# A change to a kernel

A Trainium2 kernel in raw Bass. Each change is traced through the code before it is run; then its result is given, and at the end why.

## The inputs

The reference program's inputs, by name, type and shape:

~~~text
x: float32 [16, 128, 128]
cond_256: float32 [16, 32]
fside_BxS_0: float32 [16, 128]
L0_cond_norm_w: float32 [128, 32]
L0_cond_up_w: float32 [1024, 128]
L0_cond_down_w: float32 [128, 512]
L1_cond_W_t1: float32 [128, 32]
L1_cond_b_t1: float32 [128]
L1_cond_W_t2: float32 [128, 128]
L1_cond_b_t2: float32 [128]
L1_cond_W_c: float32 [768, 128]
L1_cond_b_c: float32 [768]
L1_cond_W_qkv: float32 [384, 128]
L1_cond_b_qkv: float32 [384]
L1_cond_W_o: float32 [128, 128]
L1_cond_b_o: float32 [128]
L1_cond_W_f1: float32 [512, 128]
L1_cond_b_f1: float32 [512]
L1_cond_W_f2: float32 [128, 512]
L1_cond_b_f2: float32 [128]
L2_cond_weight: float32 [128]
L2_cond_bias: float32 [128]
L2_cond_lin_w: float32 [128, 32]
L2_cond_lin_b: float32 [128]
L3_cond_Wd: float32 [128, 128]
L3_cond_bd: float32 [128]
L3_cond_Wu: float32 [128, 128]
L3_cond_bu: float32 [128]
L3_cond_Wdd: float32 [16384, 32]
L3_cond_bdd: float32 [16384]
L3_cond_Wdu: float32 [16384, 32]
L3_cond_bdu: float32 [16384]
~~~

## The kernel

This version passes the check below. Parts that the changes do not touch are left out, as marked.

~~~python
from contextlib import ExitStack
import concourse.bass as bass
from concourse import mybir
ALU = mybir.AluOpType
ACT = mybir.ActivationFunctionType
F32 = mybir.dt.float32
BF16 = mybir.dt.bfloat16
F16 = mybir.dt.float16
AX_X = mybir.AxisListType.X
B = 16
P = 128
D = 128
FF = 512
NF = FF // D
CD = 32
NH = 16
DH = D // NH
GROUP = 4
FAST = (6, 2)
WIDE = (4, 4)
ROW = 64
NCH = NH // 2
NPROD = 6
NROW = NPROD * DH
NROWM = NROW + 3
HB = NH // 2
VW = DH + 2
VN = 128
VPAD = -(-VN // VW) - 1
QD = 32 // 8
ROUND16 = 1536.0
ROUND32 = 12582912.0
SM_SCALE = float(DH) ** -0.5
UP, QKV, WO, WF1, WF2 = 0, 1024, 1408, 1536, 2048
WC, WT2, WD, WU, BDD, BDU, VEC = 2560, 3328, 3456, 3584, 3712, 3840, 3968
NW = 4096
DW_BANK = (3, 4, 5, 6, 3, 4, 1, 2)
STAT_PARTS = (slice(0, 12), slice(12, B))
R_FSIDE, R_BT1, R_BT2, R_BC, R_BO, R_BF1, R_BF2, R_L2W, R_L2B, R_LINB, R_BD, NVEC = (
    0, 16, 17, 18, 24, 25, 29, 30, 31, 32, 33, 34)
G1, B1, G2, B2, A1, A2 = range(6)
def build_program(nc, t_in, out):
    ctx = ExitStack()
    with ctx:
        def sb(name, shape, dt=F32):
            return ctx.enter_context(nc.sbuf_tensor(name, shape, dt))
        def sem(name):
            return ctx.enter_context(nc.semaphore(name))
        bank = [ctx.enter_context(nc.psum_tensor(f"bank{i}", [P, 512], F32)) for i in range(3)]
        s_banks = ctx.enter_context(nc.psum_tensor("s_banks", [P, 2, 512], F32))
        st_banks = ctx.enter_context(nc.psum_tensor("st_banks", [P, 2, 512], F32))
        bank7 = ctx.enter_context(nc.psum_tensor("bank7", [P, 512], F32))
        bk = [bank[0][:, :], bank[1][:, :], bank[2][:, :], s_banks[:, 0, :], s_banks[:, 1, :],
              st_banks[:, 0, :], st_banks[:, 1, :], bank7[:, :]]
# ... lines 55 to 80 left out
        bfa2 = sb("bfa2", [P, B])
        w2 = sb("w2", [P, 1])
        c2 = sb("c2", [P, 2, B])
        bqkv = sb("bqkv", [P, 3 * D])
        bu_row = sb("bu_row", [P, D])
# ... lines 86 to 89 left out
        hl_blocks = sb("hl_blocks", [P, 4, B])
        wd_b = sb("wd_b", [P, B, D])
        wu_b = sb("wu_b", [P, B, D])
        wd_base = sb("wd_base", [P, D])
        wu_base = sb("wu_base", [P, D])
        x = sb("x", [P, B, D])
        x1 = sb("x1", [P, B, D])
# ... lines 97 to 139 left out
        xn3 = sb("xn3", [P, 2, D])
        outT = sb("outT", [P, 2, D])
        wd_now = sb("wd_now", [P, 2, D])
        wu_now = sb("wu_now", [P, 2, D])
        dT = sb("dT", [P, D])
        stack32 = stack[:, :, :, :, :].bitcast(F32)
        names = """ld_up ld_down ld_w ld_vec ld_cond ld_wdd ld_wdu ld_bias out_written ident_ready const_ready
            ident16_ready natT_done upT_ready wts_ready vecT_ready small_done small_ready dsum_ready dtot_done
            wmean_ready wround_ready down16_ready downT_done downT_ready vec1_done scale0_ready z1_ready th1_ready
            s1_ready vec2_done z2_ready th2_ready s2_ready cvec_done cvec_ready aux_ready c2_ready wddt_ready
            hl_ready dw_done dw_ready base_ready ssq_ready ms_ready rinv_ready
            h0_ready hTp_done hT_ready u_done gate_ready hid_ready amax_ready s127_ready qs_ready osc_ready
            hq_ready hqTp_done hqT_ready y_done x1_ready bn1_ready agg_ready var_ready rstd1_ready shift_ready
# ... lines 153 to 155 left out
            xn2_ready h2Tp_done h2T_ready f1_done g2_ready f2_done fT_ready f3_done x3_ready bn3_ready
            mv3_ready ve3_ready rstd3_ready xn3_ready xn3T_done outT_ready wnow_ready dn_done dT_ready up_done
            fin_ready pool_began stack_ready""".split()
        s = {n: sem(n) for n in names}
        s_x = [sem(f"ld_x{g}") for g in range(B // GROUP)]
        def upto(eng, name, n):
            if not isinstance(n, int) or n > 0:
                eng.wait_ge(s[name], n)
        def pipeline(eng, step, lag, first, unroll):
            for t in range(first):
                step(t, t)
            with eng.Fori(0, (B - first) // unroll) as turn:
                for i in range(unroll):
                    step(turn * unroll + (first + i), first + i)
            for t in range(B, B + lag):
                step(t, t)
        def on(t, lo, lag):
            return lo >= lag and not (isinstance(t, int) and t - lag >= B)
        def counted(t):
            return min(t + 1, B) if isinstance(t, int) else t + 1
        def col(ap, t):
            return ap[:, t] if isinstance(t, int) else ap[:, bass.ds(t, 1)]
        def tile(ap, t):
            return ap[:, t, :] if isinstance(t, int) else ap[:, bass.ds(t, 1), :].rearrange("p o d -> p (o d)")
        def pcol(ap, t):
            return ap[:, t:t + 1] if isinstance(t, int) else ap[:, bass.ds(t, 1)]
        def vec(r, n=1):
            return wt[:, VEC + r:VEC + r + n]
        block = ctx.enter_context(nc.Block())
        @block.sync
        def _(sp):
            def rows(a):
                return a.rearrange("(r p) d -> p r d", p=P)
            def nat3(c0, n):
                return nat[:, c0:c0 + n * D].rearrange("p (r d) -> p r d", d=D)
            x_v = t_in["x"].rearrange("b p d -> p b d")
            sp.dma_start(x[:, 0:GROUP, :], x_v[:, 0:GROUP, :]).then_inc(s_x[0], 16)
            sp.dma_start(nat3(UP, 8), rows(t_in["L0_cond_up_w"])).then_inc(s["ld_up"], 16)
            sp.dma_start(down_nat[:, :], t_in["L0_cond_down_w"]).then_inc(s["ld_down"], 16)
            for g in range(1, B // GROUP):
                sp.dma_start(x[:, GROUP * g:GROUP * (g + 1), :], x_v[:, GROUP * g:GROUP * (g + 1), :]).then_inc(s_x[g], 16)
            sp.dma_start(nat3(QKV, 3), rows(t_in["L1_cond_W_qkv"])).then_inc(s["ld_w"], 16)
            sp.dma_start(nat[:, WO:WO + D], t_in["L1_cond_W_o"]).then_inc(s["ld_w"], 16)
            sp.dma_start(nat3(WF1, 4), rows(t_in["L1_cond_W_f1"])).then_inc(s["ld_w"], 16)
            sp.dma_start(nat[:, WF2:WF2 + FF], t_in["L1_cond_W_f2"]).then_inc(s["ld_w"], 16)
            sp.dma_start(nat3(WC, 6), rows(t_in["L1_cond_W_c"])).then_inc(s["ld_w"], 16)
            sp.dma_start(nat[:, WT2:WT2 + D], t_in["L1_cond_W_t2"]).then_inc(s["ld_w"], 16)
            sp.dma_start(nat[:, WD:WD + D], t_in["L3_cond_Wd"]).then_inc(s["ld_w"], 16)
            sp.dma_start(wdd_nat[:, :], t_in["L3_cond_Wdd"].rearrange("(n d) h -> n (d h)", d=D)).then_inc(s["ld_wdd"], 16)
            vrow = nat[:, VEC:VEC + D]
            sp.dma_start(vrow[R_FSIDE:R_FSIDE + B, :], t_in["fside_BxS_0"]).then_inc(s["ld_vec"], 16)
            for r, n, name in ((R_BT1, 1, "L1_cond_b_t1"), (R_BT2, 1, "L1_cond_b_t2"), (R_BC, 6, "L1_cond_b_c"),
                               (R_BO, 1, "L1_cond_b_o"), (R_BF1, 4, "L1_cond_b_f1"), (R_BF2, 1, "L1_cond_b_f2"),
                               (R_L2W, 1, "L2_cond_weight"), (R_L2B, 1, "L2_cond_bias"), (R_LINB, 1, "L2_cond_lin_b"),
                               (R_BD, 1, "L3_cond_bd")):
                sp.dma_start(vrow[r:r + n, :], t_in[name].rearrange("(n d) -> n d", d=D)).then_inc(s["ld_vec"], 16)
            sp.dma_start(nat[:, WU:WU + D], t_in["L3_cond_Wu"]).then_inc(s["ld_vec"], 16)
            sp.dma_start(nat[:, BDD:BDD + D], t_in["L3_cond_bdd"].rearrange("(n d) -> n d", d=D)).then_inc(s["ld_vec"], 16)
            sp.dma_start(nat[:, BDU:BDU + D], t_in["L3_cond_bdu"].rearrange("(n d) -> n d", d=D)).then_inc(s["ld_vec"], 16)
            sp.dma_start(bqkv[:, :], t_in["L1_cond_b_qkv"].rearrange("(o n) -> o n", o=1).broadcast_to([P, 3 * D])
                         ).then_inc(s["ld_bias"], 16)
            sp.dma_start(bu_row[:, :], t_in["L3_cond_bu"].rearrange("(o n) -> o n", o=1).broadcast_to([P, D])
                         ).then_inc(s["ld_bias"], 16)
            sp.dma_start(wdu_nat[:, :], t_in["L3_cond_Wdu"].rearrange("(n d) h -> n (d h)", d=D)).then_inc(s["ld_wdu"], 16)
            out_v = out.rearrange("b p d -> p b d")
            for g in range(B // GROUP):
                sp.wait_ge(s["fin_ready"], GROUP * (g + 1))
                sp.dma_start(out_v[:, 4 * g:4 * g + 4, :], x[:, 4 * g:4 * g + 4, :]).then_inc(s["out_written"], 16)
            sp.wait_ge(s["out_written"], 16 * (B // GROUP))
        @block.gpsimd
        def _(pool):
# ... lines 227 to 241 left out
            def quantise(t, lo):
                if on(t, lo, 2):
                    u = t - 2
                    i = (lo - 2) % 2
                    upto(pool, "hqTp_done", u - 1)
                    pool.wait_ge(s["qs_ready"], u + 1)
                    pool.sem_inc(s["pool_began"], 1)
                    pool.tensor_scalar(hq[:, i, :], hid[:, i, :], qs[:, i:i + 1], ROUND16, ALU.mult, ALU.add
                                       ).then_inc(s["hq_ready"], 1)
            pipeline(pool, quantise, 2, *FAST)
            for n, c in enumerate(STAT_PARTS):
                pool.wait_ge(s["var_ready"], n + 1)
                pool.tensor_tensor(rstd[:, c], vtmp[:, 4, c], neghalf[:, c], ALU.pow).then_inc(s["rstd1_ready"], 1)
                pool.wait_ge(s["rstd1_ready"], n + 1)
                pool.tensor_tensor(shift[:, c], negmean[:, c], rstd[:, c], ALU.mult).then_inc(s["shift_ready"], 1)
            def duplicate(t, lo):
                if on(t, lo, 0):
                    i = lo % 4
                    pool.wait_ge(s["split_ready"], t + 1)
                    pool.sem_inc(s["pool_began"], 1)
                    q, k = stack32[:, i, 0], stack32[:, i, 1]
                    w = DH // 2
                    def at(a, n):
                        return a[:, :, n * w:(n + 1) * w]
                    def twice(a, n):
                        return at(a, n).unsqueeze(2).broadcast_to([P, NH, 2, w])
                    pool.tensor_copy(q[:, :, 3 * w:7 * w].rearrange("p h (r c) -> p h r c", r=2)[:, :, :, 0:w], twice(q, 0))
                    pool.tensor_copy(at(q, 1), at(q, 4))
                    pool.tensor_copy(k[:, :, w:3 * w].rearrange("p h (r c) -> p h r c", r=2), twice(k, 0))
                    pool.tensor_copy(at(k, 3), at(k, 4)).then_inc(s["dup_ready"], 1)
            pipeline(pool, duplicate, 0, *WIDE)
            for n, c in enumerate(STAT_PARTS):
                pool.wait_ge(s["var2_ready"], n + 1)
                pool.tensor_tensor(rstd[:, c], vtmp[:, 4, c], neghalf[:, c], ALU.pow).then_inc(s["rstd2_ready"], 1)
            def adapter(t, lo):
                if on(t, lo, 2):
                    i = (lo - 2) % 2
                    u = t - 2
                    pool.wait_ge(s["ve3_ready"], u + 1)
                    pool.tensor_tensor(rstd3[:, i:i + 1], ve3[:, i:i + 1], neghalf[:, 0:1], ALU.pow
                                       ).then_inc(s["rstd3_ready"], 1)
                if on(t, lo, 4):
                    i = (lo - 4) % 2
                    u = t - 4
                    pool.wait_ge(s["dw_ready"], 8)
                    pool.wait_ge(s["base_ready"], 2)
                    if lo - 4 >= 2:
                        pool.wait_ge(s["up_done"], u - 1)
                    pool.tensor_tensor(wd_now[:, i, :], tile(wd_b, u), wd_base[:, :], ALU.add).then_inc(s["wnow_ready"], 1)
                    pool.tensor_tensor(wu_now[:, i, :], tile(wu_b, u), wu_base[:, :], ALU.add).then_inc(s["wnow_ready"], 1)
            pipeline(pool, adapter, 4, *FAST)
        @block.tensor
        def _(pe):
            pe.wait_ge(s["ident_ready"], 1)
            def turn(b, c0, n=4, rows=P):
                for j in range(n):
                    mm = pe.transpose(bk[b][:, j * D:j * D + rows], nat[0:rows, c0 + j * D:c0 + (j + 1) * D],
                                      ident[0:rows, 0:rows])
                mm.then_inc(s["natT_done"], 1)
            pe.wait_ge(s["ld_cond"], 16 * 4)
            pe.transpose(bk[3][:, 0:B], cond4[:, :, :].rearrange("b q h -> b (q h)"), ident[0:B, 0:B])
            for j, w in enumerate((wt1_nat, normw_nat, linw_nat)):
                mm = pe.transpose(bk[3][0:CD, (j + 1) * D:(j + 2) * D], w[:, :], ident[:, :])
            mm.then_inc(s["small_done"], 1)
            pe.wait_ge(s["ld_up"], 16)
            turn(0, 0)
            turn(1, 512)
            pe.wait_ge(s["small_ready"], 2)
            for j in (1, 0, 2):
                mm = pe.matmul(bk[4][:, j * B:(j + 1) * B], small[:, j, :], condT[0:CD, :], start=True, stop=True)
            mm.then_inc(s["vec1_done"], 1)
            pe.wait_ge(s["dsum_ready"], 1)
            pe.wait_ge(s["const_ready"], 3)
            pe.matmul(bk[2][:, 0:1], ones[:, :], wmean[:, 0:1], start=True, stop=True).then_inc(s["dtot_done"], 1)
            pe.wait_ge(s["ld_w"], 16 * 7)
            turn(6, 1024)
            turn(7, 1536)
# ... lines 319 to 332 left out
            def mlp_a(t, lo):
# ... lines 334 to 371 left out
                if isinstance(t, int) and t == B + 3:
# ... lines 373 to 377 left out
                    mm.then_inc(s["cvec_done"], 1)
            pipeline(pe, mlp_a, 5, *FAST)
            pe.wait_ge(s["hid_ready"], B)
            pe.wait_ge(s["x1_ready"], B)
# ... lines 382 to 387 left out
            def adapter_weights(n):
                w, k = (wdd_t, wdu_t)[n // 4], n % 4
                for j in range(8):
                    mm = pe.matmul(bk[DW_BANK[n]][:, j * 64:(j + 1) * 64],
                                   w[:, :].rearrange("p (a l) -> p l a", l=32)[:, 8 * k + j, :], blocks,
                                   start=True, stop=True)
                mm.then_inc(s["dw_done"], 1)
            def heads(hf):
                for c in range(4):
                    for j in range(2):
                        yield j, c, 4 * hf + c
            def values(u, slot, hf):
                pe.wait_ge(s["probs_ready"], 2 * u + hf + 1)
                v = vaug[:, slot, :, :].rearrange("p h w -> p (h w)")
                for j, c, ch in heads(hf):
                    w = slice((2 * ch + j) * VW, (2 * ch + j) * VW + VN)
                    mm = pe.matmul(bk[7][:, w], probs[:, hf, j, c, :], v[:, w], start=True, stop=True)
                mm.then_inc(s["pv_done"], 1)
            def rows_of(j, n):
                return slice(ROW * j, ROW * j + n)
            def stacked(b, i, which, done):
                for c in range(NCH):
                    mm = pe.transpose(bkb[b][:, c * P:(c + 1) * P],
                                      stack[:, i, which, 2 * c:2 * c + 2, :].rearrange("p h r -> p (h r)"), identb[:, :])
                mm.then_inc(s[done], 1)
            def plain_scores(u, i, hf):
                upto(pe, "max_ready", 2 * u + hf)
                for j, c, ch in heads(hf):
                    r = rows_of(j, NROW)
                    mm = pe.matmul(s_banks[:, j, c * P:(c + 1) * P], qst[r, ch, :], kst[r, i, ch, :],
                                   start=True, stop=True)
                mm.then_inc(s["s_done"], 1)
            def turned_scores(u, i, hf):
                upto(pe, "probs_ready", 2 * u + hf)
                for j, c, ch in heads(hf):
                    r = rows_of(j, NROWM)
                    mm = pe.matmul(st_banks[:, j, c * P:(c + 1) * P], kst[r, i, ch, :], qst2[r, ch, :],
                                   start=True, stop=True)
                mm.then_inc(s["st_done"], 1)
            def attend(t, lo):
# ... lines 428 to 466 left out
                if on(t, lo, 2):
                    if lo == 2:
                        pe.wait_ge(s["dw_ready"], 2)
                    pe.wait_ge(s["kst_ready"], a + 1)
                    pe.wait_ge(s["qst_ready"], a + 1)
# ... lines 472 to 475 left out
                    pe.wait_ge(s["q2_ready"], B)
                    adapter_weights(7)
                if on(t, lo, 4):
                    pe.wait_ge(s["oT_ready"], c + 1)
                    pe.matmul(bk[0][:, 0:P], wt[:, WO:WO + D], oT[:, :], start=True, stop=True).then_inc(s["yp_done"], 1)
                if on(t, lo, 3):
                    if lo == 3:
                        pe.wait_ge(s["dw_ready"], 4)
                    pe.wait_ge(s["q2_ready"], b + 1)
                    turned_scores(b, (lo - 3) % 2, 0)
                if on(t, lo, 4):
                    pe.wait_ge(s["yT_ready"], c + 1)
                    pe.transpose(bk[0][:, 0:P], yT[:, :], ident[:, :]).then_inc(s["y2_done"], 1)
                if on(t, lo, 2):
                    plain_scores(a, (lo - 2) % 2, 1)
                if lo < 2:
                    adapter_weights(2 * lo + 1)
                if on(t, lo, 3):
                    turned_scores(b, (lo - 3) % 2, 1)
                    upto(pe, "o_ready", b)
                    values(b, (lo - 3) % 4, 0)
            pipeline(pe, attend, 4, *WIDE)
            pe.wait_ge(s["probs_ready"], 2 * B)
            pe.wait_ge(s["x2_ready"], B + 1)
            pe.wait_ge(s["dw_ready"], 8)
            def mlp_c(t, lo):
                if on(t, lo, 2):
                    u, i = t - 2, (lo - 2) % 2
                    pe.wait_ge(s["g2_ready"], u + 1)
                    upto(pe, "fT_ready", u)
                    for c in range(NF):
                        mm = pe.matmul(bk[3][:, 0:P], wt[:, WF2 + c * D:WF2 + (c + 1) * D], g2T[:, i, c * P:(c + 1) * P],
                                       start=(c == 0), stop=(c == NF - 1))
                    mm.then_inc(s["f2_done"], 1)
                if on(t, lo, 5):
                    u, i = t - 5, (lo - 5) % 2
                    pe.wait_ge(s["outT_ready"], u + 1)
                    pe.wait_ge(s["wnow_ready"], 2 * u + 2)
                    pe.matmul(bk[6][:, 0:P], wd_now[:, i, :], outT[:, i, :], start=True, stop=True).then_inc(s["dn_done"], 1)
                if on(t, lo, 0):
                    pe.wait_ge(s["xn2_ready"], t + 1)
                    upto(pe, "h2T_ready", t)
                    pe.transpose(bk[0][:, 0:P], xn[:, :], ident[:, :]).then_inc(s["h2Tp_done"], 1)
                if on(t, lo, 1):
                    u, i = t - 1, (lo - 1) % 2
                    pe.wait_ge(s["h2T_ready"], u + 1)
                    if lo - 1 >= 2:
                        pe.wait_ge(s["g2_ready"], u - 1)
                    for c in range(NF):
                        mm = pe.matmul(bk[1 + i][:, c * P:(c + 1) * P], wt[:, WF1 + c * D:WF1 + (c + 1) * D], h2T[:, i, :],
                                       start=True, stop=True)
                    mm.then_inc(s["f1_done"], 1)
                if on(t, lo, 2):
                    u = t - 2
                    pe.wait_ge(s["fT_ready"], u + 1)
                    upto(pe, "x3_ready", u)
                    pe.transpose(bk[4][:, 0:P], fT[:, :], ident[:, :]).then_inc(s["f3_done"], 1)
                if on(t, lo, 4):
                    u, i = t - 4, (lo - 4) % 2
                    pe.wait_ge(s["xn3_ready"], u + 1)
                    upto(pe, "outT_ready", u)
                    pe.transpose(bk[5][:, 0:P], xn3[:, i, :], ident[:, :]).then_inc(s["xn3T_done"], 1)
                if on(t, lo, 5):
                    u, i = t - 5, (lo - 5) % 2
                    pe.wait_ge(s["dT_ready"], u + 1)
                    upto(pe, "fin_ready", u)
                    pe.matmul(bk[7][:, 0:D], dT[:, :], wu_now[:, i, :], start=True, stop=False)
                    pe.matmul(bk[7][:, 0:D], outT[:, i, :], ident[:, :], start=False, stop=True).then_inc(s["up_done"], 1)
            pipeline(pe, mlp_c, 5, *FAST)
        @block.scalar
        def _(act):
            act.dma_start(cond4[:, :, :], t_in["cond_256"].unsqueeze(1).broadcast_to([B, 4, CD])).then_inc(s["ld_cond"], 16)
            act.dma_start(normw_nat[:, :], t_in["L0_cond_norm_w"]).then_inc(s["ld_cond"], 16)
            act.dma_start(wt1_nat[:, :], t_in["L1_cond_W_t1"]).then_inc(s["ld_cond"], 16)
            act.dma_start(linw_nat[:, :], t_in["L2_cond_lin_w"]).then_inc(s["ld_cond"], 16)
            act.wait_ge(s["natT_done"], 2)
            act.copy(wt[:, 512:1024], bk[1]).then_inc(s["upT_ready"], 1)
            act.wait_ge(s["natT_done"], 4)
            act.copy(wt[:, 1536:2048], bk[7]).then_inc(s["wts_ready"], 1)
            act.wait_ge(s["natT_done"], 5)
            act.copy(wt[:, 2048:2560], bk[3]).then_inc(s["wts_ready"], 1)
            act.wait_ge(s["downT_done"], 1)
            act.copy(down_wT[:, :, :].rearrange("p c d -> p (c d)"), bk16[5][:, 0:FF]).then_inc(s["downT_ready"], 1)
            act.wait_ge(s["natT_done"], 6)
            act.copy(wt[:, 2560:3072], bk[2]).then_inc(s["wts_ready"], 1)
            act.wait_ge(s["scale0_ready"], 1)
            def mlp_a(t, lo):
                if on(t, lo, 0):
                    act.wait_ge(s["rinv_ready"], t // GROUP + 1 if isinstance(t, int) else B // GROUP)
                    if lo >= 2:
                        act.wait_ge(s["hTp_done"], t - 1)
                    act.activation(h0[:, lo % 2, :], tile(x, t), ACT.Copy, scale=pcol(rinv, t)).then_inc(s["h0_ready"], 1)
                if on(t, lo, 2):
                    i = (lo - 2) % 2
                    act.wait_ge(s["u_done"], t - 2 + 1)
                    act.activation(gate[:, i, :], bk[3 + i], ACT.Gelu).then_inc(s["gate_ready"], 1)
                if on(t, lo, 0):
                    act.wait_ge(s["hTp_done"], t + 1)
                    act.activation(hT[:, lo % 2, :], bk[0][:, 0:P], ACT.Copy, scale=pcol(scale0, t)).then_inc(s["hT_ready"], 1)
                if on(t, lo, 4):
                    i = (lo - 4) % 2
                    act.wait_ge(s["hqTp_done"], t - 4 + 1)
                    act.activation(hqT[:, i, :], bk16[5][:, 0:FF], ACT.Copy, bias=-ROUND16).then_inc(s["hqT_ready"], 1)
                if isinstance(t, int) and t == B:
                    act.wait_ge(s["natT_done"], 9)
                    act.copy(wt[:, VEC:VEC + NVEC], bk[7][:, 384:384 + NVEC]).then_inc(s["vecT_ready"], 1)
                    act.copy(wt[:, 3584:3968], bk[7][:, 0:384]).then_inc(s["vecT_ready"], 1)
                if isinstance(t, int) and t == B + 1:
                    act.wait_ge(s["z1_ready"], 3)
                    act.wait_ge(s["vecT_ready"], 1)
                    act.activation(z1[:, 1, :], z1[:, 0, :], ACT.Tanh, scale=0.5).then_inc(s["th1_ready"], 1)
                    act.activation(tanb[:, :], z2[:, 1, :], ACT.Tanh, bias=vec(R_LINB)).then_inc(s["th1_ready"], 1)
                if isinstance(t, int) and t == B + 2:
                    act.wait_ge(s["z2_ready"], 1)
                    act.activation(z2[:, 1, :], z2[:, 0, :], ACT.Tanh, scale=0.5).then_inc(s["th2_ready"], 1)
            pipeline(act, mlp_a, 4, *FAST)
            def adapter_out(n):
                act.wait_ge(s["dw_done"], n + 1)
                dst = (wd_b, wu_b)[n // 4][:, :, :].rearrange("p b (q l) -> p l q b", q=4)
                k = n % 4
                act.copy(dst[:, 8 * k:8 * k + 8, :, :], bk[DW_BANK[n]].rearrange("p (l q b) -> p l q b", l=8, q=4)
                         ).then_inc(s["dw_ready"], 1)
            def attend(t, lo):
                b, c = t - 3, t - 4
                if on(t, lo, 0):
# ... lines 601 to 604 left out
                    upto(act, "h1Tp_done", t)
                    act.activation(xn[:, :], tile(x1, t), ACT.Identity, bias=pcol(shift, t), scale=pcol(rstd, t)
                                   ).then_inc(s["xn_ready"], 1)
                if on(t, lo, 2):
                    act.wait_ge(s["qp_done"], t - 2 + 1)
                    act.copy(qst[:, :, :].rearrange("p c k -> p (c k)"), bkb[1]).then_inc(s["qst_ready"], 1)
                if on(t, lo, 0):
                    act.wait_ge(s["h1Tp_done"], t + 1)
                    act.activation(h1T[:, :], bk[0][:, 0:P], ACT.Identity, bias=pcol(cvec[:, B1, :], t),
                                   scale=pcol(cvec[:, G1, :], t)).then_inc(s["h1T_ready"], 1)
                def exps(hf):
                    act.wait_ge(s["st_done"], 2 * b + hf + 1)
                    upto(act, "pv_done", 2 * b + hf - 1)
                    act.activation(probs[:, hf].rearrange("p j c q -> p j (c q)"), st_banks[:, :, :], ACT.Exp,
                                   scale=SM_SCALE).then_inc(s["probs_ready"], 1)
                if on(t, lo, 4):
                    act.wait_ge(s["op_done"], c + 1)
                    act.copy(oT[:, :], bk[0][:, 0:P]).then_inc(s["oT_ready"], 1)
                    act.wait_ge(s["yp_done"], c + 1)
                    act.activation(yT[:, :], bk[0][:, 0:P], ACT.Identity, bias=pcol(boa1, c),
                                   scale=pcol(cvec[:, A1, :], c)).then_inc(s["yT_ready"], 1)
                if on(t, lo, 3):
                    exps(0)
                if on(t, lo, 3):
                    exps(1)
                for n in {0: (0,), 1: (1, 2), 2: (3,), B + 2: (4, 5), B + 3: (6, 7)}.get(t if isinstance(t, int) else None, ()):
                    adapter_out(n)
            pipeline(act, attend, 4, *WIDE)
            def mlp_c(t, lo):
                if on(t, lo, 2):
                    u = t - 2
                    act.wait_ge(s["f2_done"], u + 1)
                    act.activation(fT[:, :], bk[3][:, 0:P], ACT.Identity, bias=pcol(bfa2, u),
                                   scale=pcol(cvec[:, A2, :], u)).then_inc(s["fT_ready"], 1)
                if on(t, lo, 5):
                    u = t - 5
                    act.wait_ge(s["dn_done"], u + 1)
                    act.activation(dT[:, :], bk[6][:, 0:P], ACT.Relu, bias=vec(R_BD)).then_inc(s["dT_ready"], 1)
                if on(t, lo, 0):
                    act.wait_ge(s["h2Tp_done"], t + 1)
                    act.activation(h2T[:, lo % 2, :], bk[0][:, 0:P], ACT.Identity, bias=pcol(cvec[:, B2, :], t),
                                   scale=pcol(cvec[:, G2, :], t)).then_inc(s["h2T_ready"], 1)
                if on(t, lo, 1):
                    u, i = t - 1, (lo - 1) % 2
                    act.wait_ge(s["f1_done"], u + 1)
                    if lo - 1 >= 2:
                        act.wait_ge(s["f2_done"], u - 1)
                    for c in range(NF):
                        a = act.activation(g2T[:, i, c * P:(c + 1) * P], bk[1 + i][:, c * P:(c + 1) * P],
                                           ACT.Gelu_apprx_tanh, bias=vec(R_BF1 + c))
                    a.then_inc(s["g2_ready"], 1)
                if on(t, lo, 4):
                    u, i = t - 4, (lo - 4) % 2
                    act.wait_ge(s["xn3T_done"], u + 1)
                    act.activation(outT[:, i, :], bk[5][:, 0:P], ACT.Identity, bias=pcol(c2[:, 1, :], u), scale=w2[:, :]
                                   ).then_inc(s["outT_ready"], 1)
            pipeline(act, mlp_c, 5, *FAST)
        @block.vector
        def _(dve):
            dve.sem_inc(s["x2_ready"], 1)
            def squares(g):
                c = slice(GROUP * g, GROUP * (g + 1))
                dve.wait_ge(s_x[g], 16)
                dve.tensor_tensor(x1[:, c, :], x[:, c, :], x[:, c, :], ALU.mult).then_inc(s["ssq_ready"], 1)
                dve.wait_ge(s["ssq_ready"], 2 * g + 1)
                dve.tensor_reduce(ssq[:, 0, c], x1[:, c, :], AX_X, ALU.add).then_inc(s["ssq_ready"], 1)
                dve.wait_ge(s["ssq_ready"], 2 * g + 2)
                dve.tensor_scalar(ssq[:, 1, c], ssq[:, 0, c], 1.0 / D, 1e-6, ALU.mult, ALU.add).then_inc(s["ms_ready"], 1)
            dve.wait_ge(s["ident_ready"], 1)
            dve.tensor_copy(ident16[:, :], ident[:, :]).then_inc(s["ident16_ready"], 1)
            dve.tensor_copy(identb[:, :], ident[:, :]).then_inc(s["ident16_ready"], 1)
            squares(0)
            dve.wait_ge(s["ld_down"], 16)
            dve.tensor_reduce(wmean[:, 0:1], down_nat[:, :], AX_X, ALU.add, apply_absolute_value=True
                              ).then_inc(s["dsum_ready"], 1)
            dve.wait_ge(s["small_done"], 1)
            dve.tensor_copy(condT[:, :], bk[3][:, 0:B]).then_inc(s["small_ready"], 1)
            dve.tensor_copy(small[:, :, :].rearrange("p a d -> p (a d)"), bk[3][0:CD, D:4 * D]).then_inc(s["small_ready"], 1)
            dve.wait_ge(s["natT_done"], 1)
            dve.tensor_copy(wt[:, 0:512], bk[0]).then_inc(s["upT_ready"], 1)
            dve.wait_ge(s["vec1_done"], 1)
            dve.tensor_scalar(scale0[:, :], bk[4][:, B:2 * B], 1.0, None, ALU.add).then_inc(s["scale0_ready"], 1)
            dve.tensor_copy(z1[:, 2, :], bk[4][:, 0:B])
            dve.tensor_copy(z2[:, 1, :], bk[4][:, 2 * B:3 * B]).then_inc(s["z1_ready"], 1)
# ... lines 689 to 694 left out
            dve.wait_ge(s["wround_ready"], 1)
            dve.tensor_scalar(down_q[:, :], down_nat[:, :], wmean[:, 2:3], ROUND32, ALU.mult, ALU.add
                              ).then_inc(s["wround_ready"], 1)
            dve.wait_ge(s["wround_ready"], 2)
            dve.tensor_scalar(down_nat[:, :], down_q[:, :], -ROUND32, 1.0, ALU.add, ALU.min).then_inc(s["wround_ready"], 1)
            dve.wait_ge(s["wround_ready"], 3)
            dve.tensor_scalar(down_t16[:, :], down_nat[:, :], -1.0, None, ALU.max).then_inc(s["down16_ready"], 1)
# ... lines 702 to 714 left out
            def aggregate(n, agg, var):
                c = STAT_PARTS[n]
                me, mo = bnst[:, c, 1], bnst[:, c, 4]
                dve.tensor_tensor(vtmp[:, 0, c], me, mo, ALU.add)
                dve.tensor_tensor(vtmp[:, 1, c], me, mo, ALU.subtract)
                dve.tensor_tensor(vtmp[:, 2, c], bnst[:, c, 2], bnst[:, c, 5], ALU.add).then_inc(s[agg], 1)
                dve.wait_ge(s[agg], 2 * n + 1)
                dve.tensor_scalar(negmean[:, c], vtmp[:, 0, c], -0.5, None, ALU.mult)
                dve.tensor_tensor(vtmp[:, 3, c], vtmp[:, 1, c], vtmp[:, 1, c], ALU.mult)
                dve.tensor_scalar(vtmp[:, 5, c], vtmp[:, 2, c], 1.0 / D, 1e-5, ALU.mult, ALU.add).then_inc(s[agg], 1)
                dve.wait_ge(s[agg], 2 * n + 2)
                dve.scalar_tensor_tensor(out=vtmp[:, 4, c], in0=vtmp[:, 3, c], scalar=0.25, in1=vtmp[:, 5, c],
                                         op0=ALU.mult, op1=ALU.add).then_inc(s[var], 1)
            def mlp_a(t, lo):
                if isinstance(t, int) and t == B + 1:
# ... lines 730 to 737 left out
                if on(t, lo, 5):
                    u = t - 5
                    dve.wait_ge(s["y_done"], u + 1)
                    dve.scalar_tensor_tensor(out=tile(x1, u), in0=bk[6][:, 0:D], scalar=pcol(osc, u), in1=tile(x, u),
                                             op0=ALU.mult, op1=ALU.add).then_inc(s["x1_ready"], 1)
                if on(t, lo, 2):
                    u, i = t - 2, (lo - 2) % 2
# ... lines 745 to 747 left out
                if on(t, lo, 5):
                    u = t - 5
                    dve.wait_ge(s["x1_ready"], u + 1)
                    dve.bn_stats(tile(bnst, u), tile(x1, u)).then_inc(s["bn1_ready"], 1)
                if on(t, lo, 2):
                    u, i = t - 2, (lo - 2) % 2
# ... lines 754 to 757 left out
                    dve.reciprocal(qs[:, i:i + 1], s127[:, i:i + 1]).then_inc(s["qs_ready"], 1)
                    dve.tensor_scalar(pcol(osc, u), s127[:, i:i + 1], wmean[:, 1:2], None, ALU.mult
                                      ).then_inc(s["osc_ready"], 1)
                if isinstance(t, int) and t == B:
                    dve.wait_ge(s["vecT_ready"], 1)
                    dve.tensor_scalar(z1[:, 0, :], z1[:, 2, :], vec(R_BT1), None, ALU.add).then_inc(s["z1_ready"], 1)
                    dve.tensor_scalar(w2[:, :], vec(R_L2W), vec(R_L2W), None, ALU.mult).then_inc(s["z1_ready"], 1)
                if isinstance(t, int) and t == B + 1:
                    dve.wait_ge(s["th1_ready"], 2)
                    dve.scalar_tensor_tensor(out=z1[:, 2, :], in0=z1[:, 1, :], scalar=1.0, in1=z1[:, 0, :],
                                             op0=ALU.add, op1=ALU.mult).then_inc(s["th1_ready"], 1)
                    dve.tensor_scalar(c2[:, 0, :], tanb[:, :], vec(R_L2B), vec(R_L2W), ALU.add, ALU.mult
                                      ).then_inc(s["c2_ready"], 1)
                    dve.wait_ge(s["th1_ready"], 3)
                    dve.tensor_scalar(z1[:, 2, :], z1[:, 2, :], 0.5, None, ALU.mult).then_inc(s["s1_ready"], 1)
                    dve.wait_ge(s["c2_ready"], 1)
                    dve.tensor_scalar(c2[:, 1, :], c2[:, 0, :], vec(R_L2B), None, ALU.add).then_inc(s["c2_ready"], 1)
                if isinstance(t, int) and t == B + 2:
                    dve.wait_ge(s["vec2_done"], 1)
                    dve.scalar_tensor_tensor(out=z2[:, 0, :], in0=bk[0][:, 0:B], scalar=vec(R_BT2), in1=vec(R_FSIDE, B),
                                             op0=ALU.add, op1=ALU.add).then_inc(s["z2_ready"], 1)
                    dve.wait_ge(s["th2_ready"], 1)
                    dve.scalar_tensor_tensor(out=z2[:, 2, :], in0=z2[:, 1, :], scalar=1.0, in1=z2[:, 0, :],
                                             op0=ALU.add, op1=ALU.mult).then_inc(s["th2_ready"], 1)
                    dve.wait_ge(s["th2_ready"], 2)
                    dve.tensor_scalar(z2[:, 2, :], z2[:, 2, :], 0.5, None, ALU.mult).then_inc(s["s2_ready"], 1)
                if isinstance(t, int) and t == B + 3:
                    dve.wait_ge(s["cvec_done"], 1)
                    dve.tensor_tensor(cvec[:, :, :], bk[7][:, 0:6 * B].rearrange("p (j b) -> p j b", b=B),
                                      vec(R_BC, 6).unsqueeze(2).broadcast_to([P, 6, B]), ALU.add
                                      ).then_inc(s["cvec_ready"], 1)
                    dve.wait_ge(s["vecT_ready"], 2)
                    dve.scalar_tensor_tensor(out=wd_base[:, :], in0=wt[:, BDD:BDD + D], scalar=0.1, in1=wt[:, WD:WD + D],
                                             op0=ALU.mult, op1=ALU.add).then_inc(s["base_ready"], 1)
                    dve.scalar_tensor_tensor(out=wu_base[:, :], in0=wt[:, BDU:BDU + D], scalar=0.1, in1=wt[:, WU:WU + D],
                                             op0=ALU.mult, op1=ALU.add).then_inc(s["base_ready"], 1)
                if isinstance(t, int) and t == B + 4:
                    dve.wait_ge(s["cvec_ready"], 1)
                    dve.tensor_scalar(boa1[:, :], cvec[:, A1, :], vec(R_BO), None, ALU.mult).then_inc(s["aux_ready"], 1)
                    dve.tensor_scalar(bfa2[:, :], cvec[:, A2, :], vec(R_BF2), None, ALU.mult).then_inc(s["aux_ready"], 1)
            pipeline(dve, mlp_a, 5, *FAST)
            dve.wait_ge(s["bn1_ready"], B)
            aggregate(1, "agg_ready", "var_ready")
            dve.wait_ge(s["ld_bias"], 32)
            def attend(t, lo):
# ... lines 803 to 819 left out
                if on(t, lo, 0):
                    dve.wait_ge(s["qkv_done"], t + 1)
                    dve.tensor_tensor(qk[:, :, :].rearrange("p a d -> p (a d)"), bk[1][:, 0:2 * D], bqkv[:, 0:2 * D],
                                      ALU.add).then_inc(s["qk_ready"], 1)
                    dve.tensor_tensor(vaug[:, lo % 4, 0:NH, 0:DH], bk[1][:, 2 * D:3 * D].rearrange("p (h d) -> p h d", d=DH),
                                      bqkv[:, 2 * D:3 * D].rearrange("p (h d) -> p h d", d=DH), ALU.add
                                      ).then_inc(s["qk_ready"], 1)
                def maxima(hf):
                    dve.wait_ge(s["s_done"], 2 * a + hf + 1)
                    o = nmax[:, HB * hf:HB * (hf + 1)].rearrange("p (c j) -> p j c", j=2)
                    dve.tensor_reduce(o, s_banks[:, :, :].rearrange("p j (c k) -> p j c k", k=P), AX_X, ALU.max,
                                      negate=True).then_inc(s["max_ready"], 1)
                if on(t, lo, 2):
                    maxima(0)
                if on(t, lo, 4):
                    dve.wait_ge(s["y2_done"], c + 1)
                    dve.tensor_tensor(tile(x2, c), bk[0][:, 0:D], tile(x1, c), ALU.add).then_inc(s["x2_ready"], 1)
                if on(t, lo, 0):
                    i = lo % 4
# ... lines 839 to 857 left out
                if on(t, lo, 4):
                    dve.wait_ge(s["x2_ready"], c + 2)
                    dve.bn_stats(tile(bnst, c), tile(x2, c)).then_inc(s["bn2_ready"], 1)
                if on(t, lo, 2):
                    dve.wait_ge(s["max_ready"], 2 * a + 2)
                    m = [stack[:, (lo - 2) % 4, 0, :, NROW + n] for n in range(3)]
                    dve.tensor_copy(m[0], nmax[:, :]).then_inc(s["max_part"], 1)
                    dve.wait_ge(s["max_part"], 3 * a + 1)
                    dve.tensor_tensor(nmr[:, :], nmax[:, :], m[0], ALU.subtract).then_inc(s["max_part"], 1)
                    dve.wait_ge(s["max_part"], 3 * a + 2)
                    dve.tensor_copy(m[1], nmr[:, :]).then_inc(s["max_part"], 1)
                    dve.wait_ge(s["max_part"], 3 * a + 3)
                    dve.tensor_tensor(m[2], nmr[:, :], m[1], ALU.subtract).then_inc(s["m_ready"], 1)
                if isinstance(t, int) and t == B:
                    dve.wait_ge(s["ld_wdu"], 16)
                    dve.wait_ge(s["wddt_ready"], 1)
                    dve.transpose(wdu_t[:, 0:D * CD // 2], wdu_nat[:, 0:D * CD // 2])
                if isinstance(t, int) and t == B + 1:
                    dve.transpose(wdu_t[:, D * CD // 2:], wdu_nat[:, D * CD // 2:]).then_inc(s["wddt_ready"], 1)
            pipeline(dve, attend, 4, *WIDE)
            dve.wait_ge(s["bn2_ready"], B)
            aggregate(1, "agg2_ready", "var2_ready")
            dve.wait_ge(s["rstd2_ready"], 1)
            def mlp_c(t, lo):
                if on(t, lo, 0):
                    upto(dve, "h2Tp_done", t)
                    if isinstance(t, int) is False or t >= STAT_PARTS[0].stop:
                        dve.wait_ge(s["rstd2_ready"], 2)
                    dve.tensor_scalar(xn[:, :], tile(x2, t), pcol(negmean, t), pcol(rstd, t), ALU.add, ALU.mult
                                      ).then_inc(s["xn2_ready"], 1)
                if on(t, lo, 3):
                    u, i = t - 3, (lo - 3) % 2
                    upto(dve, "xn3T_done", u - 1)
                    dve.wait_ge(s["rstd3_ready"], u + 1)
                    dve.tensor_scalar(xn3[:, i, :], x3[:, i, :], mv3[:, i, 0:1], rstd3[:, i:i + 1], ALU.subtract, ALU.mult
                                      ).then_inc(s["xn3_ready"], 1)
                if on(t, lo, 2):
                    u, i = t - 2, (lo - 2) % 2
                    dve.wait_ge(s["f3_done"], u + 1)
                    dve.tensor_tensor(x3[:, i, :], bk[4][:, 0:D], tile(x2, u), ALU.add).then_inc(s["x3_ready"], 1)
                    dve.wait_ge(s["x3_ready"], u + 1)
                    dve.bn_stats(st3[:, i, :], x3[:, i, :]).then_inc(s["bn3_ready"], 1)
                    dve.wait_ge(s["rstd2_ready"], 1)
                    dve.wait_ge(s["bn3_ready"], u + 1)
                    dve.bn_aggr(mv3[:, i, :], st3[:, i, :]).then_inc(s["mv3_ready"], 1)
                    dve.wait_ge(s["mv3_ready"], u + 1)
                    dve.tensor_scalar(ve3[:, i:i + 1], mv3[:, i, 1:2], 1e-5, None, ALU.add).then_inc(s["ve3_ready"], 1)
                if on(t, lo, 5):
                    u = t - 5
                    dve.wait_ge(s["up_done"], u + 1)
                    dve.tensor_tensor(tile(x, u), bk[7][:, 0:D], bu_row[:, :], ALU.add).then_inc(s["fin_ready"], 1)
            pipeline(dve, mlp_c, 5, *FAST)
_INS = ['x', 'cond_256', 'fside_BxS_0', 'L0_cond_norm_w', 'L0_cond_up_w', 'L0_cond_down_w', 'L1_cond_W_t1',
        'L1_cond_b_t1', 'L1_cond_W_t2', 'L1_cond_b_t2', 'L1_cond_W_c', 'L1_cond_b_c', 'L1_cond_W_qkv',
        'L1_cond_b_qkv', 'L1_cond_W_o', 'L1_cond_b_o', 'L1_cond_W_f1', 'L1_cond_b_f1', 'L1_cond_W_f2',
        'L1_cond_b_f2', 'L2_cond_weight', 'L2_cond_bias', 'L2_cond_lin_w', 'L2_cond_lin_b', 'L3_cond_Wd',
        'L3_cond_bd', 'L3_cond_Wu', 'L3_cond_bu', 'L3_cond_Wdd', 'L3_cond_bdd', 'L3_cond_Wdu', 'L3_cond_bdu']
def kernel(**inputs):
    import numpy as _np
    import concourse.bacc as _bacc
    from concourse import mybir as _mybir
    from concourse.bass_utils import run_bass_kernel_spmd as _run
    nc = _bacc.Bacc("TRN2", target_bir_lowering=False, num_devices=1)
    arrays, args = {}, {}
    for name in _INS:
        a = _np.ascontiguousarray(inputs[name])
        arrays[f"in_{name}_dram"] = a
        args[name] = nc.dram_tensor(f"in_{name}_dram", a.shape, _mybir.dt.from_np(a.dtype), kind="ExternalInput").ap()
    out = nc.dram_tensor("out_dram", (B, P, D), _mybir.dt.float32, kind="ExternalOutput").ap()
    build_program(nc, args, out)
    r = _run(nc, [arrays], core_ids=[0])
    return r.results[0]["out_dram"]
~~~

## The check

Each version is built for the chip and then run in the instruction-level simulator with its race detector on. The run must end, and the outputs must be finite and agree with the reference within bounds. A version can fail by a data race, a semaphore race, a deadlock, NaN or inf, wrong values, a read of memory that it has not written, or a refusal by the build. The simulator fills memory that was never written with NaN and refuses most reads of bytes that still belong to an earlier tile. The race detector takes semaphore waits and drains, with what follows from them, as order. Queue order serves between TensorE's matmuls and transposes, except in the row-tile case below; on another engine it does not order a compute instruction's write after an earlier compute instruction's read, whatever the distance. It also counts as data races, when nothing orders them, two engines on one PSUM bank and 32-partition quadrant, reads included; two matmuls from different row tiles of one tiling mode into one bank and quadrant; and two Pool instructions in which different Q7 cores both read or both write the same 16 partitions, the cores being counted from each operand's start partition. A wait on an engine's compute instruction covers its earlier compute instructions. Most reads of SBUF or PSUM bytes last written under another tensor's name are refused, padding included.

## Change 1, to the kernel above

~~~diff
--- before.py
+++ after.py
@@ -274,22 +274,22 @@
                 pool.wait_ge(s["var2_ready"], n + 1)
                 pool.tensor_tensor(rstd[:, c], vtmp[:, 4, c], neghalf[:, c], ALU.pow).then_inc(s["rstd2_ready"], 1)
             def adapter(t, lo):
-                if on(t, lo, 2):
-                    i = (lo - 2) % 2
-                    u = t - 2
+                if on(t, lo, 5):
+                    i = (lo - 5) % 2
+                    u = t - 5
+                    pool.wait_ge(s["dw_ready"], 8)
+                    pool.wait_ge(s["base_ready"], 2)
+                    if lo - 5 >= 2:
+                        pool.wait_ge(s["up_done"], u - 1)
+                    pool.tensor_tensor(wd_now[:, i, :], tile(wd_b, u), wd_base[:, :], ALU.add).then_inc(s["wnow_ready"], 1)
+                    pool.tensor_tensor(wu_now[:, i, :], tile(wu_b, u), wu_base[:, :], ALU.add).then_inc(s["wnow_ready"], 1)
+                if on(t, lo, 3):
+                    i = (lo - 3) % 2
+                    u = t - 3
                     pool.wait_ge(s["ve3_ready"], u + 1)
                     pool.tensor_tensor(rstd3[:, i:i + 1], ve3[:, i:i + 1], neghalf[:, 0:1], ALU.pow
                                        ).then_inc(s["rstd3_ready"], 1)
-                if on(t, lo, 4):
-                    i = (lo - 4) % 2
-                    u = t - 4
-                    pool.wait_ge(s["dw_ready"], 8)
-                    pool.wait_ge(s["base_ready"], 2)
-                    if lo - 4 >= 2:
-                        pool.wait_ge(s["up_done"], u - 1)
-                    pool.tensor_tensor(wd_now[:, i, :], tile(wd_b, u), wd_base[:, :], ALU.add).then_inc(s["wnow_ready"], 1)
-                    pool.tensor_tensor(wu_now[:, i, :], tile(wu_b, u), wu_base[:, :], ALU.add).then_inc(s["wnow_ready"], 1)
-            pipeline(pool, adapter, 4, *FAST)
+            pipeline(pool, adapter, 5, *FAST)
         @block.tensor
         def _(pe):
             pe.wait_ge(s["ident_ready"], 1)
@@ -499,16 +499,16 @@
             pe.wait_ge(s["x2_ready"], B + 1)
             pe.wait_ge(s["dw_ready"], 8)
             def mlp_c(t, lo):
-                if on(t, lo, 2):
-                    u, i = t - 2, (lo - 2) % 2
+                if on(t, lo, 3):
+                    u, i = t - 3, (lo - 3) % 2
                     pe.wait_ge(s["g2_ready"], u + 1)
                     upto(pe, "fT_ready", u)
                     for c in range(NF):
                         mm = pe.matmul(bk[3][:, 0:P], wt[:, WF2 + c * D:WF2 + (c + 1) * D], g2T[:, i, c * P:(c + 1) * P],
                                        start=(c == 0), stop=(c == NF - 1))
                     mm.then_inc(s["f2_done"], 1)
-                if on(t, lo, 5):
-                    u, i = t - 5, (lo - 5) % 2
+                if on(t, lo, 6):
+                    u, i = t - 6, (lo - 6) % 2
                     pe.wait_ge(s["outT_ready"], u + 1)
                     pe.wait_ge(s["wnow_ready"], 2 * u + 2)
                     pe.matmul(bk[6][:, 0:P], wd_now[:, i, :], outT[:, i, :], start=True, stop=True).then_inc(s["dn_done"], 1)
@@ -525,23 +525,23 @@
                         mm = pe.matmul(bk[1 + i][:, c * P:(c + 1) * P], wt[:, WF1 + c * D:WF1 + (c + 1) * D], h2T[:, i, :],
                                        start=True, stop=True)
                     mm.then_inc(s["f1_done"], 1)
-                if on(t, lo, 2):
-                    u = t - 2
+                if on(t, lo, 3):
+                    u = t - 3
                     pe.wait_ge(s["fT_ready"], u + 1)
                     upto(pe, "x3_ready", u)
                     pe.transpose(bk[4][:, 0:P], fT[:, :], ident[:, :]).then_inc(s["f3_done"], 1)
-                if on(t, lo, 4):
-                    u, i = t - 4, (lo - 4) % 2
+                if on(t, lo, 5):
+                    u, i = t - 5, (lo - 5) % 2
                     pe.wait_ge(s["xn3_ready"], u + 1)
                     upto(pe, "outT_ready", u)
                     pe.transpose(bk[5][:, 0:P], xn3[:, i, :], ident[:, :]).then_inc(s["xn3T_done"], 1)
-                if on(t, lo, 5):
-                    u, i = t - 5, (lo - 5) % 2
+                if on(t, lo, 6):
+                    u, i = t - 6, (lo - 6) % 2
                     pe.wait_ge(s["dT_ready"], u + 1)
                     upto(pe, "fin_ready", u)
                     pe.matmul(bk[7][:, 0:D], dT[:, :], wu_now[:, i, :], start=True, stop=False)
                     pe.matmul(bk[7][:, 0:D], outT[:, i, :], ident[:, :], start=False, stop=True).then_inc(s["up_done"], 1)
-            pipeline(pe, mlp_c, 5, *FAST)
+            pipeline(pe, mlp_c, 6, *FAST)
         @block.scalar
         def _(act):
             act.dma_start(cond4[:, :, :], t_in["cond_256"].unsqueeze(1).broadcast_to([B, 4, CD])).then_inc(s["ld_cond"], 16)
@@ -631,19 +631,24 @@
                     adapter_out(n)
             pipeline(act, attend, 4, *WIDE)
             def mlp_c(t, lo):
-                if on(t, lo, 2):
-                    u = t - 2
+                if on(t, lo, 3):
+                    u = t - 3
                     act.wait_ge(s["f2_done"], u + 1)
                     act.activation(fT[:, :], bk[3][:, 0:P], ACT.Identity, bias=pcol(bfa2, u),
                                    scale=pcol(cvec[:, A2, :], u)).then_inc(s["fT_ready"], 1)
-                if on(t, lo, 5):
-                    u = t - 5
+                if on(t, lo, 6):
+                    u = t - 6
                     act.wait_ge(s["dn_done"], u + 1)
                     act.activation(dT[:, :], bk[6][:, 0:P], ACT.Relu, bias=vec(R_BD)).then_inc(s["dT_ready"], 1)
                 if on(t, lo, 0):
                     act.wait_ge(s["h2Tp_done"], t + 1)
                     act.activation(h2T[:, lo % 2, :], bk[0][:, 0:P], ACT.Identity, bias=pcol(cvec[:, B2, :], t),
                                    scale=pcol(cvec[:, G2, :], t)).then_inc(s["h2T_ready"], 1)
+                if on(t, lo, 5):
+                    u, i = t - 5, (lo - 5) % 2
+                    act.wait_ge(s["xn3T_done"], u + 1)
+                    act.activation(outT[:, i, :], bk[5][:, 0:P], ACT.Identity, bias=pcol(c2[:, 1, :], u), scale=w2[:, :]
+                                   ).then_inc(s["outT_ready"], 1)
                 if on(t, lo, 1):
                     u, i = t - 1, (lo - 1) % 2
                     act.wait_ge(s["f1_done"], u + 1)
@@ -653,12 +658,7 @@
                         a = act.activation(g2T[:, i, c * P:(c + 1) * P], bk[1 + i][:, c * P:(c + 1) * P],
                                            ACT.Gelu_apprx_tanh, bias=vec(R_BF1 + c))
                     a.then_inc(s["g2_ready"], 1)
-                if on(t, lo, 4):
-                    u, i = t - 4, (lo - 4) % 2
-                    act.wait_ge(s["xn3T_done"], u + 1)
-                    act.activation(outT[:, i, :], bk[5][:, 0:P], ACT.Identity, bias=pcol(c2[:, 1, :], u), scale=w2[:, :]
-                                   ).then_inc(s["outT_ready"], 1)
-            pipeline(act, mlp_c, 5, *FAST)
+            pipeline(act, mlp_c, 6, *FAST)
         @block.vector
         def _(dve):
             dve.sem_inc(s["x2_ready"], 1)
@@ -885,14 +885,14 @@
                         dve.wait_ge(s["rstd2_ready"], 2)
                     dve.tensor_scalar(xn[:, :], tile(x2, t), pcol(negmean, t), pcol(rstd, t), ALU.add, ALU.mult
                                       ).then_inc(s["xn2_ready"], 1)
-                if on(t, lo, 3):
-                    u, i = t - 3, (lo - 3) % 2
+                if on(t, lo, 4):
+                    u, i = t - 4, (lo - 4) % 2
                     upto(dve, "xn3T_done", u - 1)
                     dve.wait_ge(s["rstd3_ready"], u + 1)
                     dve.tensor_scalar(xn3[:, i, :], x3[:, i, :], mv3[:, i, 0:1], rstd3[:, i:i + 1], ALU.subtract, ALU.mult
                                       ).then_inc(s["xn3_ready"], 1)
-                if on(t, lo, 2):
-                    u, i = t - 2, (lo - 2) % 2
+                if on(t, lo, 3):
+                    u, i = t - 3, (lo - 3) % 2
                     dve.wait_ge(s["f3_done"], u + 1)
                     dve.tensor_tensor(x3[:, i, :], bk[4][:, 0:D], tile(x2, u), ALU.add).then_inc(s["x3_ready"], 1)
                     dve.wait_ge(s["x3_ready"], u + 1)
@@ -902,11 +902,11 @@
                     dve.bn_aggr(mv3[:, i, :], st3[:, i, :]).then_inc(s["mv3_ready"], 1)
                     dve.wait_ge(s["mv3_ready"], u + 1)
                     dve.tensor_scalar(ve3[:, i:i + 1], mv3[:, i, 1:2], 1e-5, None, ALU.add).then_inc(s["ve3_ready"], 1)
-                if on(t, lo, 5):
-                    u = t - 5
+                if on(t, lo, 6):
+                    u = t - 6
                     dve.wait_ge(s["up_done"], u + 1)
                     dve.tensor_tensor(tile(x, u), bk[7][:, 0:D], bu_row[:, :], ALU.add).then_inc(s["fin_ready"], 1)
-            pipeline(dve, mlp_c, 5, *FAST)
+            pipeline(dve, mlp_c, 6, *FAST)
 _INS = ['x', 'cond_256', 'fside_BxS_0', 'L0_cond_norm_w', 'L0_cond_up_w', 'L0_cond_down_w', 'L1_cond_W_t1',
         'L1_cond_b_t1', 'L1_cond_W_t2', 'L1_cond_b_t2', 'L1_cond_W_c', 'L1_cond_b_c', 'L1_cond_W_qkv',
         'L1_cond_b_qkv', 'L1_cond_W_o', 'L1_cond_b_o', 'L1_cond_W_f1', 'L1_cond_b_f1', 'L1_cond_W_f2',
~~~

### Trace

1. The diff, hunk by hunk.
   - Pool `adapter`: the `wd_now`/`wu_now` adds move from lag 4 to lag 5 and to the front of the step. The `rstd3` power moves from lag 2 to lag 3. The pipeline lag goes from 4 to 5. Semaphores: `dw_ready`, `base_ready`, `up_done`, `wnow_ready`, `ve3_ready`, `rstd3_ready`.
   - PE `mlp_c`: f2 (bank 3) and f3 (bank 4) go from lag 2 to 3. The xn3 transpose (bank 5) goes from 4 to 5. The dn (bank 6) and up (bank 7) matmuls go from 5 to 6. Pipeline lag 6.
   - ACT `mlp_c`: `fT` at lag 3, `dT` at lag 6, `outT` at lag 5 and placed before the gelu. Pipeline lag 6.
   - DVE `mlp_c`: `xn3` at lag 4, `x3`/`st3`/`mv3`/`ve3` at lag 3, `fin` at lag 6. Pipeline lag 6.
   No new buffer, shape or operand appears.

2. Loop shape. `FAST = (6, 2)`: `step(t, t)` runs for t=0..5, then five turns with `step(turn * unroll + (first + i), first + i)`, so `lo` is 6 or 7 while t is 6,7, ..., 14,15. The tail is t=16..20 on Pool and t=16..21 on the others. Does every lag activate in the loop? `on` needs `lo >= lag`, and 6 >= 6 holds. Does each stage run 16 times? At lag 6: t=6..15 gives u=0..9 and t=16..21 gives u=10..15. At Pool lag 5: t=5 gives u=0, the loop gives u=1..10, and t=16..20 gives u=11..15. Slot parity: `(lo - 5) % 2` at lo=6 is 1, with u=1,3,...,9. This agrees with PE's `(lo - 6) % 2`, which at lo=7 is 1, with u=1,3,...,9. The counts and slots close.

3. Is there a circular wait? Trace t=6.
   - PE f2(3) needs `g2_ready` 4, from ACT t=4.
   - dn(0) needs `outT_ready` 1 (ACT t=5) and `wnow_ready` 2 (Pool t=5).
   - The h2 transpose needs `xn2_ready` 7, which is first in DVE t=6.
   - f1(5) needs `h2T_ready` 6, from ACT t=5.
   - f3(3) needs `fT_ready` 4. ACT gets it from f2(3).
   - The xn3(1) transpose needs `xn3_ready` 2, from DVE t=5, which needs `rstd3_ready` 2 from Pool t=4.
   - up(0) needs `dT_ready` 1, from ACT after dn(0).
   - Pool t=7 first waits `up_done` >= 1, met at the end of PE t=6, then makes rstd3(4) for DVE t=8. Nothing PE needs at t=6 lies behind that wait.
   - ACT outT(1) precedes the gelu for u=5. It needs the transpose late in PE t=6, and PE needs that gelu only at t=8.
   No cycle appears.

4. The pool guard: `if lo - 5 >= 2:` then `pool.wait_ge(s["up_done"], u - 1)`. Which trips execute the wait?
   - t=5, lo=5: u=0, no wait, fresh slot 0.
   - t=6, lo=6: u=1, 6-5=1, no wait, fresh slot 1.
   - t=7, lo=7: u=2, 2 >= 2, waits `up_done` >= 1. Slot 0 was read by up(0). Closed.
   - t=8, lo=6: u=3, 6-5=1, no wait. Slot 1 was read by dn(1) and up(1).
   - t=14, lo=6: u=9, no wait. Slot 1 was read by dn(7) and up(7).
   - t=16..20: lo=t, the wait is present.
   In the first half of the loop body `lo` is the Python constant 6, so that half has no such wait on any of its five turns. With lag 4 the values were 2 and 3, and both took the wait.

5. Does another wait order Pool's write of `wu_now[:, 1, :]` for u=3 after PE's read in up(1)? Pool's last waits before it are at t=7: `up_done` >= 1 (only up(0)), then `ve3_ready` >= 5 for rstd3(4). At t=8 come `dw_ready` 8 and `base_ready` 2, both long met.
   Follow `ve3_ready` 5 back. DVE makes ve3(4) at t=7 after `f3_done` >= 5. PE's t=7 order is f2(4), dn(1), h2 transpose, f1(6), f3(4), xn3(2) transpose, up(1). So f3(4) comes before up(1) on PE. DVE's wait `up_done` >= 2 for fin(1) is at the end of its t=7 step, after ve3(4). DVE's other waits for other engines at t=7 before ve3(4) are `h2Tp_done` >= 7, `rstd2_ready` >= 2, `xn3T_done` >= 2 and `rstd3_ready` >= 4, and its t=6 step ends with `up_done` >= 1. None covers up(1).

6. Is wd_now covered? dn(1) precedes f3(4) in PE order, and a wait on an engine's compute instruction covers its earlier compute instructions, so `ve3_ready` 5 covers the read of `wd_now[:, 1, :]`. Only wu_now stays open: `pe.matmul(bk[7][:, 0:D], dT[:, :], wu_now[:, i, :], start=True, stop=False)` for u=1 reads slot 1, while Pool's tensor_tensor for u=3 writes slot 1. PE's up(1) also waits for `dT_ready` 2 and `fin_ready` 1, which can delay it while Pool goes on. The Trainium skill's architecture page says the engines run in parallel and synchronise only through semaphores, so nothing orders this write after that read. The pair repeats at u=5, 7 and 9.

7. Other reused buffers.
   - `outT`: outT(2) on ACT follows the wait `dn_done` >= 2, and dn(1) follows up(0) on PE. Closed.
   - `dT`: the same wait covers up(0).
   - `x3` and `mv3` slots: x3(4) follows `rstd3_ready` >= 4, whose Pool instruction waited `ve3_ready` >= 4, issued after xn3(2) on DVE. Closed by that chain.
   - `rstd3`: rstd3(4) follows `ve3_ready` 5, which covers xn3(2).
   - `g2T`: gelu(5) waits `f2_done` >= 4, hence f2(3).
   - Banks 3, 4, 5 and 7: `fT_ready` u, `x3_ready` u, `outT_ready` u and `fin_ready` u guard each rewrite. Bank 6: up(u) waited `dT_ready` u+1 before dn(u+1).
   - The semaphores that the moved stages raise each keep one incrementing engine and growing thresholds, so no count becomes ambiguous.

8. Weighing: the moved stages complete and their counts agree. The one fault is the guard constant meeting `lo` = 6 in the loop, which drops the `up_done` wait for odd u. The write-after-read on `wu_now` slot 1 between Pool and PE is unordered whatever the timing, and first arises at u=3. Values might still come out right if up(1) happens to run first, but a detector based on waits should report it. The forecast is a data race.

Verdict before the run: it fails with a data race (chance of passing: 4 in 100).

### Result

The version failed with a data race.

~~~text
RaceCondition: Single-core race (core 0)
WRITE(wu_now) without proper synchronization with prior op READ(wu_now) which is PE instruction #1592, but this WRITE is only synchronized with PE instructions through #1590.
Prior Instruction I-1656 :  PE Matmult wait:S[fin_ready]>=R[PE_tmp_1588] out=[dt.float32@bank7_set:[[512, 128], [1, 128]]] in=[dt.float32@wu_now_set+128:[[256, 128], [1, 128]], dt.float32@dT_set:[[128, 128], [1, 128]]] start_tensor_calc=True stop_tensor_calc=False tile_size=(128, 128) tile_position=(0, 0) 
Current Instruction I-266 :  PL TensorTensor out=[dt.float32@wu_now_set+128:[[256, 128], [1, 128]]] in=[dt.float32@wu_b_set:R[Pool_tmp_267][[2048, 128], [1, 128]], dt.float32@wu_base_set:[[128, 128], [1, 128]]] op=AluOpType.add  update:S[wnow_ready]++1
~~~

## Trying a fix

Trace steps 4 to 6 found this. The unsynchronised WRITE is Pool's I-266, into `wu_now_set+128`, slot 1; the prior READ is PE #1592, I-1656, the first up matmul, while order reaches only #1590. A repair must order Pool's write after up(u-2) for u=3 onward, as the `up_done` wait does, without adding a zero-count wait; peeling two more Pool steps supplies both.

~~~diff
--- before.py
+++ after.py
@@ -290,5 +290,5 @@
                     pool.tensor_tensor(rstd3[:, i:i + 1], ve3[:, i:i + 1], neghalf[:, 0:1], ALU.pow
                                        ).then_inc(s["rstd3_ready"], 1)
-            pipeline(pool, adapter, 5, *FAST)
+            pipeline(pool, adapter, 5, 8, 2)
         @block.tensor
         def _(pe):
~~~

Pool's loop now has `lo` 8 and 9, so both bodies wait for `up_done` at u-1; u=3 waits for 2, covering up(1). Four turns still cover t=8 to 15, and slot parity is unchanged. The new risk is a circular wait at t=8, but up(1) needs only Pool work from steps before 8. A race elsewhere, hidden by the first report, is the remaining doubt; steps 3 and 7 argue against one. Chance of passing: 91 in 100.

The patched version passed the check.

The pass confirms that peeling Pool to `lo` 8 and 9 restores the dropped wait; the patched version was not run on a chip. It cures the fault and gives up no stage move, only emitting two more straight-line steps. The try's "without adding a zero-count wait" is untested as a "must": `upto(pe, "fin_ready", u)` already waits for 0 at t=6. Mending the guard to `lo - 5 >= 1` is another place, not run.

## Why change 1 failed

A guard on `lo` is decided in Python when the body is emitted, so each copy of the step in a loop body either carries the wait on all its turns or on none. A reused slot that another engine reads needs a wait that covers its last reader, here the up matmul two tiles back. Before the change, `lo - 4` gave 2 and 3 in the loop, so both halves waited. The skill's architecture page says that engines synchronise only through semaphores, so a chip could also overwrite the operand during or before the read (not run).

The trace in hindsight. The forecast was right, by the real cause. Step 4 decided it, by evaluating `lo - 5` at the constant 6. Steps 5 and 6 held as well: they found the nearest covered instruction and named the tensor and slot. The result settles that `wu_now` is the pair reported; the cover of `wd_now` through dn(1) rests on the code. The patched version leaves the stage orders as they were, so steps 3 and 7 are borne out as far as the simulator goes.

To carry over. When a software-pipeline stage moves to a larger lag, re-evaluate every Python-time guard such as `lo - lag >= 2` at the first `lo` of the emitted loop body, since a skipped wait is then missing on every turn.
